# A change to a kernel

A Trainium2 kernel in raw Bass. Each change is traced through the code before it is run; then its result is given, and at the end why.

## The inputs

From the reference program:

~~~python
kernel_name = 'mk_decoder_postln_d1_seqx_r4_9b294b'
~~~

The reference program's inputs, by name, type and shape:

~~~text
x: float32 [4, 512, 256]
ctx_1024: float32 [4, 512, 256]
mask_Bx1x1xS2_ff0: float32 [4, 1, 1, 512]
L0_attn_Wq: float32 [256, 256]
L0_attn_bq: float32 [256]
L0_attn_Wk: float32 [256, 256]
L0_attn_bk: float32 [256]
L0_attn_Wv: float32 [256, 256]
L0_attn_bv: float32 [256]
L0_attn_Wg: float32 [256, 1]
L0_attn_bg: float32 [1]
L0_xattn_Wq: float32 [256, 256]
L0_xattn_bq: float32 [256]
L0_xattn_Wk: float32 [256, 256]
L0_xattn_bk: float32 [256]
L0_xattn_Wv: float32 [256, 256]
L0_xattn_bv: float32 [256]
L0_xattn_Wo: float32 [256, 256]
L0_xattn_bo: float32 [256]
L0_ffn_clip_x: float32 [1]
L0_ffn_clip_down: float32 [1]
L0_ffn_w_gate: float32 [704, 256]
L0_ffn_w_up: float32 [704, 256]
L0_ffn_w_down: float32 [256, 704]
~~~

## The kernel

This version passes the check below. Parts that the changes do not touch are left out, as marked.

~~~python
import math
from contextlib import ExitStack
import numpy as np
import concourse.bass as bass
from concourse import mybir
F32 = mybir.dt.float32
BF16 = mybir.dt.bfloat16
F16 = mybir.dt.float16
I32 = mybir.dt.int32
ALU = mybir.AluOpType
ACT = mybir.ActivationFunctionType
AX = mybir.AxisListType
P = 128
B, S, H = 4, 512, 256
NH, DH = 16, 16
I = 704
HC = H // P
CH = NH // HC
NT = S // P
GH = 4
NG = NH // GH
TG = GH * NT
VC = 32
IT = -(-I // P)
ISZ = [min(P, I - P * i) for i in range(IT)]
PARTS = 3
# ... lines 27 to 33 stand in the diff
DVE_LAG, ACT_LAG, POOL_LAG = 2, 0, 1
NP = 8
QMAX = 127.0
MAGIC = 12582912.0
LN_SHIFT = 43
EPS = 1e-5
LOW = -3.0e38
# ... lines 41 to 47 stand in the diff
        self.items = [[] for _ in range(TG)]
def expand(task):
    what, rest = task[0], task[1:]
    if what in ("q", "k"):
# ... lines 52 to 55 left out
    if what == "gate":
        return [("gate", *rest, 0), ("gates", *rest), ("diagonals", *rest), ("gate", *rest, 1), ("reach", *rest)]
    if what == "pens":
# ... lines 59 to 63 left out
    if what == "ln1":
# ... lines 65 to 80 left out
    return job[0] in ("q", "k", "v", "wo") or job[0] == "gate" and job[2] == 0
def make_plan():
    groups = [("s", 0, g) for g in range(NG)]
# ... lines 84 to 87 left out
    def add(group=None, tasks=(), at=(), fetch=(), stacks=None):
        p1 = None if group is None else groups.index(group)
        last = steps[-1] if steps else None
        if stacks is None:
            stacks = [p1 + 1] if p1 is not None and p1 + 1 < len(groups) else []
        s = Step(p1, last and last.p1, last and last.shift, last and last.p2, list(fetch), list(stacks))
        if s.shift is not None:
            at = [(0, ("shift", s.shift)), (5, ("m", s.shift)), (6, ("load_m", s.shift))] + list(at)
        if s.norm is not None:
            at = [(2, ("last_context", s.norm)), (2, ("oT", s.norm)),
                  (4, ("norm", s.norm))] + list(at)
        for slot, job in at:
            s.items[slot].append(job)
        for lo, hi, task in tasks:
            jobs, after = expand(task), lo
            for k, job in enumerate(jobs):
                slot = max(after, min(hi, lo + k * (hi - lo + 1) // len(jobs)))
                if job[0] in BANK_JOBS:
                    near = [i for i in (LONG_SLOTS if long_job(job) else QUIET_SLOTS)
                            if slot <= i <= slot + 1 and not any(j[0] in BANK_JOBS for j in s.items[i])]
                    slot = near[0] if near else slot
                    after = min(slot + 1, TG - 1)
                s.items[slot].append(job)
        for slot in range(1, TG):
            if any(job[0] in BANK_JOBS for job in s.items[slot - 1]):
                continue
            s.items[slot - 1] += [("half", *job) for job in s.items[slot] if long_job(job)]
# ... lines 115 to 131 stand in the diff
        add(("s", b, 1), tasks=[(0, 10, ("k", "c", b - 1)), (7, 15, ("lpB", b))])
        add(("s", b, 2), tasks=[(6, 14, ("v", "c", b - 1))]
            + ([(0, 6, ("gate", b + 1)), (8, 15, ("pens", b + 1, (0,)))] if more else []))
        add(("s", b, 3), fetch=[("cT", b)] + ([] if more else [("weights", 0)]), tasks=[(0, 9, ("wo", b - 2)), (12, 15, ("ln2", b - 2))])
        if more:
            add(("c", b - 1, 0), fetch=[("xres", b)], tasks=[(0, 15, ("pens", b + 1, (1, 2)))])
            add(("c", b - 1, 1), tasks=[(2, 13, ("q", "s", b + 1)), (0, 15, ("pens", b + 1, (3,)))])
            add(("c", b - 1, 2), tasks=[(0, 10, ("k", "s", b + 1)), (8, 15, ("residual", b))])
            add(("c", b - 1, 3), at=[(0, ("ln", b + 1))], tasks=[(5, 14, ("v", "s", b + 1)), (2, 13, ("ln1", b))])
        else:
            add(("c", b - 1, 0), fetch=[("xres", b), ("weights", 1)], tasks=[(2, 13, ("k", "c", b)), (2, 15, ("wprep", 0))])
            add(("c", b - 1, 1), tasks=[(2, 15, ("wprep", 1))])
            add(("c", b - 1, 2), tasks=[(7, 10, ("residual", b)), (13, 15, ("ln1", b))])
            add(("c", b - 1, 3), tasks=[(0, 4, ("q", "c", b)), (14, 14, ("x1bias", b))])
    add(("c", B - 1, 0), fetch=[("weights", 2)])
    add(("c", B - 1, 1), at=[(13, ("v", "c", B - 1, 0))])
    add(("c", B - 1, 2), at=[(4, ("v", "c", B - 1, 1))], tasks=[(8, 15, ("wo", B - 2))])
    add(("c", B - 1, 3), tasks=[(4, 12, ("ln2", B - 2))])
    add(tasks=[(2, 12, ("wprep", 2))])
    add()
    add(tasks=[(8, 15, ("wo", B - 1)), (15, 15, ("ln2", B - 1))])
    return groups, steps
PEN_OPS = 7
PROLOGUE = [("gate", 0, 0), ("gates", 0), ("diagonals", 0)] \
    + [("q", "s", 0, 0), ("middle", "q", "s", 0, 0), ("low", "q", "s", 0, 0),
       ("k", "s", 0, 0), ("middle", "k", "s", 0, 0), ("low", "k", "s", 0, 0),
       ("gate", 0, 1), ("reach", 0),
       ("q", "s", 0, 1), ("middle", "q", "s", 0, 1), ("low", "q", "s", 0, 1),
       ("k", "s", 0, 1), ("middle", "k", "s", 0, 1), ("low", "k", "s", 0, 1)] \
    + expand(("pens", 0, range(NT))) + [("ln", 0), ("own_rows",)]
BANK_JOBS = ("q", "k", "v", "gate", "lpB", "x1T", "c2T", "wo", "wturn", "m", "norm")
def every_job(steps):
    return PROLOGUE + [job for s in steps for slot in s.items for job in slot]
def decoder_layer(nc, a, out):
    groups, steps = make_plan()
# ... lines 167 to 170 left out
    def last_self(b):
        return groups.index(("s", b, NG - 1))
    def last_cross(b):
        return groups.index(("c", b, NG - 1))
    with ExitStack() as whole:
        def sem(name):
            return whole.enter_context(nc.semaphore(name))
        ps = whole.enter_context(nc.psum_tensor("ps", [P, 8, 512], F32))
# ... lines 179 to 184 stand in the diff
        ident_b = sb("ident_b", [P, P], BF16)
        ident_h = sb("ident_h", [P, P], F16)
        ones_f = sb("ones_f", [P, P], F32)
# ... lines 188 to 205 left out
        att = ExitStack()
        W = {n: sb("w_" + n, [P, HC, H], F32, att) for n in ("qs", "ks", "vs", "qc", "kc", "vc", "o")}
        wg = sb("wg", [P, HC], F32, att)
        bg = sb("bg", [P, 1], F32, att)
        bias_qk = sb("bias_qk", [P, 4, HC], F32, att)
        bias_v = {w: sb("bias_v" + w, [P, H], F32, att) for w in "sc"}
# ... lines 212 to 219 stand in the diff
        cT = sb("cT", [P, HC, S], F32, att)
        proj = sb("proj", [P, 2, S], F32, att)
        rest = sb("rest", [P, S], F32, att)
        parts = sb("parts", [P, 2, PARTS, S], BF16, att)
# ... lines 224 to 230 left out
        lp = sb("lp", [P, NT, S], F32, att)
# ... lines 232 to 235 left out
        probs = sb("probs", [P, NP, S], F32, att)
        unused = sb("unused", [P, 2, S], BF16, att)
        mx = sb("mx", [P, 2, NT, GH], F32, att)
        mrest = sb("mrest", [P, NT, GH], F32, att)
        mparts = sb("mparts", [P, NT, PARTS, GH], BF16, att)
        own_rows = sb("own_rows", [VC, GH], BF16, att)
        mT = sb("mT", [PARTS * GH, S], BF16, att)
        oT = sb("oT", [P, S], F32, att)
        rsum = sb("rsum", [P, NT, GH], F32, att)
        ctxt = {w: sb("ctx_" + w, [P, NT, H], F32, att) for w in "sc"}
# ... lines 246 to 252 stand in the diff
            + [V["s"][:, :, :, :].rearrange("p a b c -> p (a b c)")]
        w_raw = [r[:, 0:IT * H].rearrange("p (a b) -> p a b", a=IT) for r in w_raws[0:2]]
        att.close()
        ffn = ExitStack()
        h_all = sb("h_all", [P, IT, B * S], F32, ffn)
        h_int = sb("h_int", [P, IT, B * S], BF16, ffn)
        xq = sb("xq", [P, FT, H], BF16, ffn)
        xqT = sb("xqT", [P, HC, B * S], BF16, ffn)
        x_round = sb("x_round", [P, FT, H], F32, ffn)
        silu = sb("silu", [P, SILUS, 512], F32, ffn)
        ups = sb("ups", [P, 2, 512], F32, ffn)
        y = sb("y", [P, TC, NT, H], F32, ffn)
# ... lines 265 to 271 stand in the diff
        side_full = [sem("side_bank_full0"), sem("side_bank_full1")]
        side_free = [sem("side_bank_free0"), sem("side_bank_free1")]
        parts_made = [sem("parts_made0"), sem("parts_made1")]
# ... lines 275 to 277 left out
        stack_loaded = [sem(f"stack_loaded{i}") for i in range(RING)]
# ... lines 279 to 283 left out
        max_done = sem("max_done")
        own_rows_made = sem("own_rows_made")
# ... lines 286 to 300 left out
        var_made = sem("variances_made")
        rstd_made = sem("inverse_deviations_made")
# ... lines 303 to 310 stand in the diff
        table_ready = sem("silu_table_loaded")
        f_bank = sem("ffn_maxima_moved")
# ... lines 313 to 331 left out
        def bank(u):
            return ps[:, SIDE_BANKS[u % 2], :]
# ... lines 334 to 347 left out
        def norms_of(kind, b):
            return [unit[("norm", groups.index((kind, b, g)))] for g in range(NG)]
# ... lines 350 to 352 left out
        def multiplied(n, kt):
            before_n = sum(k == "s" for k, _, _ in groups[:n])
            return GH * (len(MUL_KT) * before_n + MUL_KT.index(kt) + 1)
        slots = [(s, i) for s in steps for i in range(TG)]
        def slots_behind(lag):
            for k in range(len(slots) + lag):
                s, i = slots[k] if k < len(slots) else (None, None)
                before_s, before_i = slots[k - lag] if k >= lag else (None, None)
# ... lines 361 to 368 stand in the diff
            return sum(by_pool(i) for i in range(n))
        def hidden(eng, n):
# ... lines 371 to 376 left out
        def _(sp):
            def rows(w):
                return w.rearrange("(c p) n -> p c n", p=P)
            for what, pairs in (("gate", [(xT[:, 0, :, :], rows(a["xT"][0])), (wg[:, :], a["Wg"]), (bg[:, :], a["bg"])]),
                                ("qk", [(W["qs"][:, :, :], rows(a["Wqs"])), (bias_qk[:, :, :], a["bqk"]),
                                        (W["ks"][:, :, :], rows(a["Wks"]))]),
                                ("v", [(W["vs"][:, :, :], rows(a["Wvs"])), (bias_v["s"][:, :], a["bvs"])])):
                for dst, src in pairs:
                    sp.dma_start(dst, src).then_inc(loaded[what], 16)
            def store_parts(jobs):
                for job in jobs:
                    if job[0] == "low":
                        what, kind, b, c = job[1:]
                        w = qk_at[job[1:]]
                        sp.wait_ge(parts_made[w % 2], w // 2 + 1)
                        sp.dma_start(parts_d[(what, kind)][b, c].rearrange("a d h n -> (d h) a n"),
                                     parts[:, w % 2, :, :]).then_inc(parts_stored[w % 2], 16)
            def load_stack(n):
                kind, b, g = groups[n]
                for x in "qk":
                    w = qk_at[(x, kind, b, g // 2)]
                    sp.wait_ge(parts_stored[w % 2], 16 * (w // 2 + 1))
                if n >= RING:
                    sp.wait_ge(exp_scores, TG * (n - RING + 1))
                slot, h = n % RING, GH * (g % 2)
                q_rows = parts_d[("q", kind)][b, g // 2, :, :, h:h + GH, :].rearrange("a d h n -> (a d) h n")
                for lo, hi in ((0, 3), (3, 5), (5, 6)):
                    sp.dma_start(QS[lo * DH:hi * DH, slot, :, :], q_rows[0:(hi - lo) * DH, :, :])\
                        .then_inc(stack_loaded[slot], 16)
                for part, (lo, hi) in enumerate(((0, 3), (3, 5), (5, 6))):
                    k_rows = parts_d[("k", kind)][b, g // 2, part, :, h:h + GH, :]
# ... lines 408 to 413 stand in the diff
            store_parts([job for job in PROLOGUE if job not in first])
            load_stack(1)
            def load_weight(n):
                src = a[("w_gate", "w_up", "w_down")[n]]
                if n == 2:
                    for c in range(HC):
                        sp.dma_start(w_raws[2][:, c * I:(c + 1) * I], src[c * P:(c + 1) * P, :])\
                            .then_inc(w_loaded[n], 16)
                else:
                    sp.dma_start(w_raw[n][:, 0:IT - 1, :], rows(src[0:P * (IT - 1), :])).then_inc(w_loaded[n], 16)
                    sp.dma_start(w_raw[n][0:ISZ[-1], IT - 1, :], src[P * (IT - 1):I, :]).then_inc(w_loaded[n], 16)
            def fetch(what, b):
                if what == "xT":
                    if b >= 2:
                        used(sp, *units_of(("v", "s", b - 2)))
                    sp.dma_start(xT[:, b % 2, :, :], rows(a["xT"][b])).then_inc(loaded["xT"], 16)
                elif what == "cT":
                    if b:
                        used(sp, *units_of(("v", "c", b - 1)))
                    sp.dma_start(cT[:, :, :], rows(a["cT"][b])).then_inc(loaded["cT"], 16)
                elif what == "xres":
                    if b >= 2:
                        sp.wait_ge(x2_made, b - 1)
                    sp.dma_start(x1[:, b % 2, :, :], a["x"][b].rearrange("(t p) n -> p t n", p=P))\
                        .then_inc(loaded[f"xres{b % 2}"], 16)
                elif what == "keys":
                    for dst, src in ((W["kc"][:, :, :], rows(a["Wkc"])), (W["vc"][:, :, :], rows(a["Wvc"])),
                                     (bias_v["c"][:, :], a["bvc"])):
                        sp.dma_start(dst, src).then_inc(loaded["keys"], 16)
                elif what == "queries":
                    for dst, src in ((W["qc"][:, :, :], rows(a["Wqc"])), (W["o"][:, :, :], rows(a["Wo"])),
# ... lines 445 to 456 stand in the diff
                        used(sp, *units_of(("lpB", B - 1)))
                        sp.wait_ge(lp_made, B)
                    elif n == 1:
                        used(sp, *units_of(("lpB", B - 1)))
                        sp.wait_ge(max_done, TG * (last_self(B - 1) + 1))
                    else:
                        sp.wait_ge(pv_done, NT * (last_self(B - 1) + 1))
# ... lines 464 to 469 stand in the diff
                    store_parts(jobs)
                for n in s.stacks:
                    load_stack(n)
                for what, b in s.fetch:
                    fetch(what, b)
                if not urgent:
                    store_parts(jobs)
            for tc in range(TC):
                sp.wait_ge(y_made, tc + 1)
                sp.dma_start(out[tc * 512:(tc + 1) * 512, :].rearrange("(t p) n -> p t n", p=P),
                             y[:, tc, :, :]).then_inc(out_stored[tc % 2], 16)
            sp.wait_ge(out_stored[0], 16 * (TC // 2))
            sp.wait_ge(out_stored[1], 16 * (TC // 2))
        @block.gpsimd
        def _(pool):
# ... lines 485 to 493 left out
            const(g.memset(minus_one[:, :], -1.0))
            const(g.iota(dist[:, :], pattern=[[-1, 2 * S - P]], base=S - P, channel_multiplier=1))
# ... lines 496 to 502 stand in the diff
            const(g.tensor_copy(ident_b[:, :], ident_f[:, :]))
            const(g.tensor_copy(ident_h[:, :], ident_f[:, :]))
# ... lines 505 to 508 left out
            def inverse_deviation():
# ... lines 510 to 513 left out
                link(g.tensor_scalar(rstd[:, k, :], mv[:, k, :, 1], EPS, None, ALU.add))
                g.tensor_tensor(rstd[:, k, :], rstd[:, k, :], minus_half[:, :], ALU.pow).then_inc(rstd_made, 1)
            def link(ins):
                nonlocal chain
                chain += 1
                ins.then_inc(pool_step, 1)
                pool.wait_ge(pool_step, chain)
            def multiply(n, i):
                T = TG * n + i
                kt = i // GH
                if groups[n][2] == 0 and i % GH == 0:
                    used(pool, unit[("lpB", groups[n][1], kt)])
                pool.wait_ge(exp_done, T + 1)
                g.tensor_tensor(probs[:, T % NP, :], probs[:, T % NP, :], penT[:, MUL_KT.index(kt), :], ALU.mult)\
                    .then_inc(pen_applied, 1)
            def shift(n):
                pool.wait_ge(max_done, TG * (n + 1))
# ... lines 531 to 539 left out
            def do(job):
# ... lines 541 to 556 left out
                elif job[0] == "x1bias":
                    used(pool, *[unit[("x1T", job[1], c)] for c in range(HC)])
                    pool.wait_ge(loaded["queries"], 16 * 3)
                    rows = x1[:, job[1] % 2, :, :]
# ... lines 561 to 569 left out
            for n in range(IT * TC):
                if by_pool(n):
                    it, tc, m, k = n // TC, n % TC, ISZ[n // TC], pools(n)
                    pool.wait_ge(up_made, k + 1)
                    g.tensor_tensor(h_all[0:m, it, tc * 512:(tc + 1) * 512], ups[0:m, k % 2, :],
                                    silu[0:m, n % SILUS, :], ALU.mult).then_inc(h_pool_made, 1)
            for tc in range(TC):
                if tc == 0:
                    pool.wait_ge(y_scaled, tc + 1)
                    rows = y[:, tc, :, :]
                    g.tensor_tensor(rows, rows, x2[:, NT * tc:NT * tc + NT, :], ALU.add).then_inc(y_summed, 1)
# ... lines 581 to 585 left out
                g.tensor_tensor(shift_y[:, k, :], mv[:, k, :, 0], rstd[:, k, :], ALU.mult).then_inc(pool_step, 1)
                chain += 1
                pool.wait_ge(pool_step, chain)
                g.tensor_tensor(shift_y[:, k, :], shift_y[:, k, :], minus_one[:, :], ALU.mult).then_inc(shift_y_made, 1)
        @block.scalar
        def _(act):
            s_ = nc.scalar
            def copy_out(dst, src, u):
                return s_.activation(dst, src, ACT.Copy).then_inc(side_free[u % 2], 1)
            def do(job):
# ... lines 596 to 598 left out
                if what in ("q", "k"):
                    kind, b, c = job[1:]
# ... lines 601 to 606 left out
                    for dst in (proj[:, w % 2, :], parts[:, w % 2, 0, :]):
                        ins = s_.activation(dst, bank(u), ACT.Identity, bias=bias_qk[:, col, c:c + 1],
                                            scale=SCALE if what == "q" else 1.0)
                    ins.then_inc(side_free[u % 2], 1)
                elif what == "middle":
                    w = qk_at[job[1:]]
                    act.wait_ge(rest_made, w + 1)
                    s_.activation(parts[:, w % 2, 1, :], rest[:, :], ACT.Copy).then_inc(middle_made, 1)
# ... lines 615 to 623 left out
                elif what == "reach":
# ... lines 625 to 627 left out
                    s_.activation(reach[:, :], w_col[:, :], ACT.Exp, scale=math.log(S - 2.0)).then_inc(reach_exp, 1)
                elif what == "ln":
                    b = job[1]
                    act.wait_ge(pen_made, b + 1)
                    if b:
                        act.wait_ge(max_done, TG * (last_self(b - 1) + 1))
                        used(act, *units_of(("lpB", b - 1))[2:])
                    s_.activation(lp[:, :, :], pen[:, :, :], ACT.Ln, scale=2.0 ** LN_SHIFT).then_inc(lp_made, 1)
                elif what == "lpB":
                    b, kt = job[1:]
                    if b:
                        if kt in MUL_KT:
                            act.wait_ge(pen_applied, multiplied(last_self(b - 1), kt))
                        else:
                            act.wait_ge(exp_scores, TG * last_self(b - 1) + GH * (kt + 1))
                    if kt in MUL_KT:
                        s_.activation(penT[:, MUL_KT.index(kt), :], bank(u), ACT.Copy, scale=2.0 ** LN_SHIFT)\
                            .then_inc(side_free[u % 2], 1)
                    else:
                        s_.activation(lpT_hi[:, log_kt.index(kt), :], bank(u), ACT.Copy).then_inc(lp_hi_made, 1)
# ... lines 648 to 651 left out
                elif what == "m":
                    n = job[1]
                    if n:
                        act.wait_ge(shift_loaded, 16 * n)
                    copy_out(mT[:, :], bank_bf(u)[0:PARTS * GH, 0:S], u)
# ... lines 657 to 663 stand in the diff
                    act.wait_ge(pv_done, NT * (n + 1))
                    if n:
                        full(act, unit[("norm", n - 1)])
                    s_.activation(oT[:, :], ps[:, PV_BANK, :], ACT.Copy).then_inc(o_copied, 1)
                elif what == "wturn":
# ... lines 669 to 673 left out
                    elif i == 1:
                        s_.activation(downT[:, 4, :], bank_bf(u)[:, 0:H], ACT.Copy)
                        copy_out(downT[0:ISZ[5], 5, :], bank_bf(u)[0:ISZ[5], H:2 * H], u)
            def exponential(n, i):
                kind, b, g = groups[n]
                T = TG * n + i
# ... lines 680 to 689 stand in the diff
                do(job)
            for s, i, items in slots_behind(ACT_LAG):
                if s is not None and s.p2 is not None:
# ... lines 693 to 695 left out
            act.wait_ge(loaded["masks"], 16 * 2)
            s_.activation(sig[:, :], clips[:, :], ACT.Exp, scale=-1.0).then_inc(f_exp, 1)
            act.wait_ge(f_exp, 1)
            s_.activation(table_call[:, :], clips[:, :], ACT.Silu).then_inc(table_ready, 1)
            def take_x(c):
                act.wait_ge(xq_turned, c + 1)
                s_.activation(xqT[:, :, c * 512:(c + 1) * 512],
                              ps[:, 4 + c, :].bitcast(BF16).rearrange("p (c n) -> p c n", c=HC), ACT.Copy)\
# ... lines 704 to 706 left out
            for n in range(IT * TC):
# ... lines 708 to 713 left out
                s_.activation(silu[0:m, n % SILUS, :], ps[0:m, 2 * (n % 4), :], ACT.Silu, scale=f_scale[0:m, it:it + 1])\
                    .then_inc(silu_made, 1)
                if by_pool(n):
# ... lines 717 to 719 left out
                    s_.activation(ups[0:m, k % 2, :], ps[0:m, 2 * (n % 4) + 1, :], ACT.Copy,
                                  scale=f_scale[0:m, IT + it:IT + it + 1]).then_inc(up_made, 1)
# ... lines 722 to 730 left out
            for tc in range(TC):
                act.wait_ge(shift_y_made, tc + 1)
                act.wait_ge(rstd_made, B * 2 + tc + 1)
                k = (2 * B + tc + 1) % 2
                for t in range(NT):
                    ins = s_.activation(y[:, tc, t, :], y[:, tc, t, :], ACT.Identity,
                                        bias=shift_y[:, k, t:t + 1], scale=rstd[:, k, t:t + 1])
                ins.then_inc(y_made, 1)
        @block.vector
        def _(dve):
# ... lines 741 to 752 left out
            def link(ins):
                leave(ins)
                settle()
            def row_max(n, i):
                kind, b, g = groups[n]
                j, t = i // NT, i % NT
# ... lines 759 to 768 stand in the diff
                full(dve, u)
                if n:
                    used(dve, unit[("norm", n - 1)])
                o = bank(u).rearrange("p (t j d) -> p t j d", t=NT, j=GH)
                link(v.reciprocal(rsum[:, :, :], o[:, :, :, DH]))
                v.tensor_tensor(
                    ctxt[kind][:, :, GH * DH * g:GH * DH * (g + 1)].rearrange("p t (j d) -> p t j d", j=GH),
                    o[:, :, :, 0:DH], rsum[:, :, :].unsqueeze(3).broadcast_to((P, NT, GH, DH)), ALU.mult)\
                    .then_inc(side_free[u % 2], 1)
            def statistics(src, t):
                ins = v.bn_stats(stats[:, t, :], src[:, t, :])
                if t == NT - 1:
                    link(ins)
# ... lines 782 to 786 left out
            def normal(dst, src, t, done):
# ... lines 788 to 790 left out
                ins = v.tensor_scalar(dst, src, mv[:, k, t, 0:1], rstd[:, k, t:t + 1], ALU.subtract, ALU.mult)
                if t == NT - 1:
                    ins.then_inc(done, 1)
            def round_to(dst, src, inverse):
                link(v.tensor_scalar(dst, src, inverse, -QMAX - 1.0, ALU.mult, ALU.max))
# ... lines 796 to 842 left out
            def round_weight(n, i):
# ... lines 844 to 849 left out
                else:
                    cols = slice(i * I, (i + 1) * I)
                    r, dst, inverse = w_raws[2][:, cols], int_rows[:, cols], w_inv[:, i:i + 1]
                    v.tensor_scalar(w_diag[:, i, :], ident_f[:, :], w_scale[:, 2 * IT + i:2 * IT + i + 1], None,
                                    ALU.mult)
                link(round_to(r, r, inverse))
# ... lines 856 to 858 left out
            def do(job):
# ... lines 860 to 862 left out
                if what == "gates":
                    used(dve, unit[("gate", job[1], 0)])
                    link(v.tensor_scalar(z_col[:, :], z_col[:, :], 1.0, None, ALU.add))
                    link(v.reciprocal(z_col[:, :], z_col[:, :]))
                    v.tensor_scalar(w_col[:, :], z_col[:, :], -1.0, 1.0, ALU.mult, ALU.add)\
                        .then_inc(gates_made, 1)
                elif what == "diagonals":
                    if job[1] == 0:
                        dve.wait_ge(consts, 7 + PARTS)
                    for t in range(NT):
                        ins = v.tensor_scalar(pen_a[:, t * P:(t + 1) * P], ident_f[:, :], z_col[:, t:t + 1], None,
                                              ALU.mult)
                    ins.then_inc(diagonals_made, 1)
                elif what == "reach":
                    dve.wait_ge(reach_exp, job[1] + 1)
# ... lines 878 to 890 stand in the diff
                    normalise(job[1])
                elif what == "v":
                    w, b, i = job[1:]
                    full(dve, u)
                    if b == 0:
                        dve.wait_ge(consts, N_CONSTS)
                        dve.wait_ge(loaded["v" if w == "s" else "keys"], 16 * (2 if w == "s" else 3))
# ... lines 898 to 900 left out
                    v.tensor_tensor(V[w][:, 2 * i:2 * i + 2, :, 0:DH],
                                    bank(u).rearrange("p (t h d) -> p t h d", t=2, h=NH),
                                    bias_v[w][:, :].rearrange("p (h d) -> p h d", h=NH).unsqueeze(1)
                                    .broadcast_to((P, 2, NH, DH)), ALU.add).then_inc(side_free[u % 2], 1)
                elif what == "lpB":
# ... lines 906 to 909 left out
                    if b:
                        dve.wait_ge(exp_scores, TG * last_self(b - 1) + GH * (kt + 1))
                    k = log_kt.index(kt)
                    v.tensor_tensor(lpT_lo[:, k, :], bank(u), lpT_hi[:, k, :], ALU.subtract)\
                        .then_inc(side_free[u % 2], 1)
                elif what == "x1sum":
                    b, t = job[1:]
                    if t == 0:
                        dve.wait_ge(loaded[f"xres{b % 2}"], 16 * (b // 2 + 1))
# ... lines 919 to 921 left out
                elif what == "x1stats":
                    statistics(x1[:, job[1] % 2, :, :], job[2])
# ... lines 924 to 934 stand in the diff
                    full(dve, u)
                    rows = x1[:, b % 2, 2 * i:2 * i + 2, :]
                    v.tensor_tensor(rows, bank(u).rearrange("p (t n) -> p t n", t=2), rows, ALU.add)\
# ... lines 938 to 945 left out
                elif what == "x2max":
                    b = job[1]
                    dve.wait_ge(x2_made, b + 1)
                    v.tensor_reduce(amax[:, b:b + 1], x2[:, NT * b:NT * b + NT, :], AX.XY, ALU.max,
# ... lines 950 to 957 left out
            dve.wait_ge(loaded["gate"], 16 * 3)
            v.tensor_scalar(bg[:, :], bg[:, :], -1.0, None, ALU.mult).then_inc(gate_ready, 1)
            dve.wait_ge(consts, 4)
            link(v.tensor_copy(neg_abs[:, :], dist[:, :]))
            link(v.scalar_tensor_tensor(neg_abs[:, :], neg_abs[:, :], -1.0, neg_abs[:, :], ALU.mult, ALU.min))
            dve.wait_ge(loaded["qk"], 16 * 3)
            v.tensor_scalar(bias_qk[:, 0:3:2, :], bias_qk[:, 0:3:2, :], SCALE, None, ALU.mult).then_inc(biases, 1)
# ... lines 965 to 987 left out
            dve.wait_ge(x2_max, B)
            whole_max(slice(0, B), 0, 5)
            def quantise_x(c):
                rows = slice(c * NT, (c + 1) * NT)
                link(round_to(x_round[:, rows, :], x2[:, rows, :], scal[:, 6:7]))
                v.tensor_scalar(xq[:, rows, :], x_round[:, rows, :], -MAGIC, None, ALU.add).then_inc(xq_made, 1)
# ... lines 994 to 998 left out
            v.tensor_scalar(f_scale[0:m, 2 * IT - 1:2 * IT], w_scale[0:m, 2 * IT - 1:2 * IT], scal[0:m, 5:6],
                            None, ALU.mult).then_inc(scales_made, 1)
# ... lines 1001 to 1009 left out
            for n in range(IT * TC):
                it, tc, m = n // TC, n % TC, ISZ[n // TC]
                if not by_pool(n):
                    dve.wait_ge(silu_made, n + 1)
                    v.scalar_tensor_tensor(h_all[0:m, it, tc * 512:(tc + 1) * 512], ps[0:m, 2 * (n % 4) + 1, :],
                                           f_scale[0:m, IT + it:IT + it + 1], silu[0:m, n % SILUS, :],
                                           ALU.mult, ALU.mult).then_inc(h_made, 1)
# ... lines 1017 to 1022 left out
            def round_h(tc):
                for lo, hi in H_GROUPS:
                    rows, cols = ISZ[lo], slice(tc * 512, (tc + 1) * 512)
# ... lines 1026 to 1042 left out
            for tc in range(TC):
                dve.wait_ge(down_full, tc + 1)
                rows = y[:, tc, :, :]
                ins = v.tensor_tensor(rows, ps[:, 2 * tc:2 * tc + 2, :].rearrange("p a (b n) -> p (a b) n", b=2),
# ... lines 1047 to 1058 left out
                else:
                    dve.wait_ge(var_made, 2 * B + tc)
# ... lines 1061 to 1065 left out
        def _(pe):
            mm, tr = nc.tensor.matmul, nc.tensor.transpose
            def do(job):
# ... lines 1069 to 1075 left out
                if what in ("q", "k"):
                    kind, b, c = job[1:]
                    src = (x1T if what == "q" else cT) if kind == "c" else xT[:, b % 2, :, :]
                    if src is x1T:
                        used(pe, *[unit[("x1T", b, k)] for k in range(HC)])
                        pe.wait_ge(loaded["queries"], 16 * 3)
                    elif src is cT:
                        pe.wait_ge(loaded["cT"], 16 * (b + 1))
                        pe.wait_ge(loaded["keys"], 16 * 3)
                    elif not b:
                        pe.wait_ge(loaded["qk"], 16 * 3)
                    else:
                        pe.wait_ge(loaded["xT"], 16 * b)
# ... lines 1089 to 1093 left out
                elif what == "v":
                    kind, b, i = job[1:]
                    if kind == "c":
                        pe.wait_ge(loaded["cT"], 16 * (b + 1))
                    products(u, i, cT if kind == "c" else xT[:, b % 2, :, :], W["v" + kind], halves)
                elif what == "gate":
                    b, i = job[1:]
                    if b and i == 0:
                        pe.wait_ge(loaded["xT"], 16 * b)
# ... lines 1103 to 1140 left out
                elif what == "wturn":
# ... lines 1142 to 1155 left out
                    else:
                        for c in range(HC):
                            ins = mm(bank(u)[:, c * P:(c + 1) * P], ones_f[:, :], w_diag[:, c, :],
# ... lines 1159 to 1164 left out
            def products(u, i, src, w, halves):
                for tt in halves:
                    for k in range(HC):
                        ins = mm(bank(u)[:, tt * H:(tt + 1) * H], src[:, k, (2 * i + tt) * P:(2 * i + tt + 1) * P],
                                 w[:, k, :], start=k == 0, stop=k == HC - 1)
                if 1 in halves:
# ... lines 1171 to 1181 stand in the diff
                kt, j, slot, T = i // GH, i % GH, n % RING, TG * n + i
# ... lines 1183 to 1189 stand in the diff
                if T >= 3:
                    pe.wait_ge(exp_done, T - 2)
                o = ps[:, EXP_BANKS[T % 3], :]
                ins = mm(o, KS[0:SM, slot, j, kt * P:(kt + 1) * P], QS[0:SM, slot, j, :],
                         start=True, stop=not logged)
                if logged:
                    k = log_kt.index(kt)
                    mm(o, ident_h[:, :], lpT_hi[:, k, :], start=False, stop=False)
                    ins = mm(o, ident_h[:, :], lpT_lo[:, k, :], start=False, stop=True)
                ins.then_inc(exp_scores, 1)
            def context(n, kt):
                kind, b, g = groups[n]
# ... lines 1202 to 1204 left out
                used(pe, unit[("v", kind, b, kt // 2)])
                T = TG * n + GH * kt
                if kind == "s" and kt in MUL_KT:
                    pe.wait_ge(pen_applied, multiplied(n, kt))
                else:
                    pe.wait_ge(exp_done, T + GH)
                for j in range(GH):
                    ins = mm(ps[VC * j:VC * (j + 1), PV_BANK, :], V[kind][:, kt, GH * g + j, :],
                             probs[:, (T + j) % NP, :], start=kt == 0, stop=kt == NT - 1)
                ins.then_inc(pv_done, 1)
            pe.wait_ge(loaded["gate"], 16 * 3)
            for job in PROLOGUE:
                do(job)
            pe.wait_ge(loaded["v"], 16 * 2)
# ... lines 1219 to 1231 left out
            def move_max(which):
                pe.wait_ge(f_top, 2 * which + 1)
                tr(ps[0:1, 6, 0:P], scal[:, 1:2], ident_f[:, :]).then_inc(f_bank, 1)
                pe.wait_ge(f_top, 2 * which + 2)
                mm(ps[:, 7, 0:1], ones_f[0:1, :], scal[0:1, 4:5], start=True, stop=True).then_inc(f_bank, 1)
# ... lines 1237 to 1263 left out
            for tc in range(TC):
                pe.wait_ge(h_clipped, len(H_GROUPS) * (tc + 1))
                for q in range(NT):
                    o = ps[:, 2 * tc + q // 2, (q % 2) * H:(q % 2 + 1) * H]
                    for it in range(IT):
                        m = ISZ[it]
                        col = (NT * tc + q) * P
                        ins = mm(o, h_int[0:m, it, col:col + P], downT[0:m, it, :], start=it == 0, stop=it == IT - 1)
                ins.then_inc(down_full, 1)
H_GROUPS = ((0, 3), (3, IT - 1), (IT - 1, IT))
N_CONSTS = 12 + PARTS
def kernel(**inputs):
    import concourse.bacc as bacc
    from concourse.bass_utils import run_bass_kernel_spmd
    x = np.asarray(inputs["x"])
    ctx = np.asarray(inputs["ctx_1024"])
    mask = np.asarray(inputs["mask_Bx1x1xS2_ff0"])
    get = {k: np.asarray(v) for k, v in inputs.items()}
    def by_dim(w):
        return w.reshape(*w.shape[:-1], HC, CH, DH).swapaxes(-1, -2).reshape(w.shape)
    def on_rows(w):
        return np.broadcast_to(w, (P, w.shape[-1]))
    def by_partition(w):
        return w.reshape(-1, P).T
    arrays = {
        "x": x, "xT": x.transpose(0, 2, 1), "cT": ctx.transpose(0, 2, 1),
        "Wqs": by_dim(get["L0_attn_Wq"]), "Wks": by_dim(get["L0_attn_Wk"]), "Wvs": get["L0_attn_Wv"],
        "Wqc": by_dim(get["L0_xattn_Wq"]), "Wkc": by_dim(get["L0_xattn_Wk"]), "Wvc": get["L0_xattn_Wv"],
        "Wo": get["L0_xattn_Wo"], "Wg": by_partition(get["L0_attn_Wg"][:, 0]),
        "bg": on_rows(get["L0_attn_bg"]),
# ... lines 1294 to 1301 stand in the diff
    nc = bacc.Bacc("TRN2", target_bir_lowering=False, num_devices=1)
    args, sent = {}, {}
    for name, v in arrays.items():
        v = np.ascontiguousarray(v)
        sent[f"in_{name}"] = v
        args[name] = nc.dram_tensor(f"in_{name}", v.shape, mybir.dt.from_np(v.dtype), kind="ExternalInput").ap()
    out = nc.dram_tensor("out", (B * S, H), F32, kind="ExternalOutput").ap()
    decoder_layer(nc, args, out)
    r = run_bass_kernel_spmd(nc, [sent], core_ids=[0])
    return r.results[0]["out"].reshape(B, S, H)
~~~

## The check

Each version is built for the chip and then run in the instruction-level simulator with its race detector on. The run must end, and the outputs must be finite and agree with the reference within bounds. A version can fail by a data race, a semaphore race, a deadlock, NaN or inf, wrong values, a read of memory that it has not written, or a refusal by the build. The simulator fills memory that was never written with NaN and refuses most reads of bytes that still belong to an earlier tile.

## Change 1, to the kernel above

~~~diff
--- before.py
+++ after.py
@@ -27,7 +27,8 @@
 SPLIT_Q = (0, 1, 2, 0, 1, 0)
 SPLIT_K = (0, 0, 0, 1, 1, 2)
 SK = len(SPLIT_Q) * DH
-SM = SK + PARTS * GH
+SX = SK + PARTS
+SM = SX + PARTS * GH
 SILUS = 4
 RING = 4
 MUL_KT = (0, 2)
@@ -41,7 +42,7 @@
 SCALE = 1.0 / math.sqrt(DH)
 FT = B * S // P
 TC = B * S // 512
-STACK_DMAS = 2 * PARTS
+STACK_DMAS = 2 * PARTS + 1
 class Step:
     def __init__(self, p1, shift, p2, norm, fetch, stacks):
         self.p1, self.shift, self.p2, self.norm, self.fetch, self.stacks = p1, shift, p2, norm, fetch, stacks
@@ -115,17 +116,17 @@
         steps.append(s)
     add(("s", 0, 0), stacks=[2, 3], fetch=[("xT", 1)],
         tasks=[(1, 4, ("v", "s", 0)), (6, 15, ("lpB", 0))])
-    add(("s", 0, 1), stacks=[], fetch=[("keys", 0), ("cT", 0)], tasks=[(0, 5, ("gate", 1)), (4, 15, ("q", "s", 1)), (7, 15, ("pens", 1, (0,)))])
-    add(("s", 0, 2), stacks=[], fetch=[("queries", 0), ("xres", 0)], tasks=[(1, 11, ("k", "s", 1)), (0, 15, ("pens", 1, (1, 2)))])
-    add(("s", 0, 3), at=[(14, ("ln", 1))], fetch=[("mask", 0), ("xres", 1)], tasks=[(0, 13, ("pens", 1, (3,)))])
-    add(("s", 1, 0), fetch=[("masks", 1)], tasks=[(1, 11, ("k", "c", 0)), (8, 14, ("v", "c", 0))])
+    add(("s", 0, 1), stacks=[], fetch=[("mask", 0), ("keys", 0), ("cT", 0)], tasks=[(0, 5, ("gate", 1)), (4, 15, ("q", "s", 1)), (7, 15, ("pens", 1, (0,)))])
+    add(("s", 0, 2), at=[(10, ("mask_parts",))], stacks=[], fetch=[("queries", 0), ("xres", 0)], tasks=[(1, 11, ("k", "s", 1)), (0, 15, ("pens", 1, (1, 2)))])
+    add(("s", 0, 3), at=[(14, ("ln", 1))], fetch=[("xres", 1)], tasks=[(0, 13, ("pens", 1, (3,)))])
+    add(("s", 1, 0), tasks=[(1, 11, ("k", "c", 0)), (8, 14, ("v", "c", 0))])
     add(("s", 1, 1), at=[(4, ("lpB", 1, 0)), (8, ("lpB", 1, 1)), (12, ("lpB", 1, 2)), (13, ("v", "s", 1, 0))])
     add(("s", 1, 2), at=[(0, ("lpB", 1, 3)), (4, ("v", "s", 1, 1))], fetch=[("xT", 2)], tasks=[(6, 9, ("residual", 0)), (12, 15, ("ln1", 0))])
-    add(("s", 1, 3), at=[(15, ("mask_col",))], tasks=[(1, 6, ("q", "c", 0)), (7, 8, ("mask", 0)), (8, 14, ("gate", 2))])
+    add(("s", 1, 3), tasks=[(1, 6, ("q", "c", 0)), (8, 14, ("gate", 2))])
     add(("c", 0, 0), fetch=[("cT", 1)], tasks=[(0, 15, ("pens", 2, (0, 1)))])
     add(("c", 0, 1), tasks=[(2, 13, ("q", "s", 2)), (0, 15, ("pens", 2, (2, 3)))])
     add(("c", 0, 2), tasks=[(0, 10, ("k", "s", 2)), (8, 15, ("residual", 1))])
-    add(("c", 0, 3), at=[(0, ("ln", 2))], tasks=[(5, 14, ("v", "s", 2)), (15, 15, ("mask", 1)), (0, 0, ("x1bias", 0)), (2, 13, ("ln1", 1))])
+    add(("c", 0, 3), at=[(0, ("ln", 2))], tasks=[(5, 14, ("v", "s", 2)), (0, 0, ("x1bias", 0)), (2, 13, ("ln1", 1))])
     for b in range(2, B):
         more = b < B - 1
         add(("s", b, 0), tasks=[(1, 12, ("q", "c", b - 1)), (14, 14, ("x1bias", b - 1))], fetch=[("xT", b + 1)] if more else [])
@@ -179,6 +180,7 @@
         MAX_BANKS, EXP_BANKS, PV_BANK, SIDE_BANKS = (0, 1), (2, 3, 4), 5, (6, 7)
         parts_d = {(x, w): nc.dram_tensor(f"parts_{x}{w}", (B, HC, PARTS, DH, CH, S), BF16, kind="Internal").ap()
                    for x in "qk" for w in "sc"}
+        mask_d = nc.dram_tensor("mask_d", (B + 1, PARTS, S), BF16, kind="Internal").ap()
         def sb(name, shape, dt, ctx=whole):
             return ctx.enter_context(nc.sbuf_tensor(name, shape, dt))
         ident_f = sb("ident_f", [P, P], F32)
@@ -212,8 +214,8 @@
         bias_o = sb("bias_o", [P, H], F32, att)
         dist = sb("dist", [P, 2 * S - P], I32, att)
         neg_abs = sb("neg_abs", [P, 2 * S - P], F32, att)
-        mask_row0 = sb("mask_row0", [P, S], F32, att)
-        mask_col = sb("mask_col", [P, B, NT], F32, att)
+        mask_f = sb("mask_f", [B + 1, S], F32, att)
+        mask_parts = sb("mask_parts", [B + 1, PARTS, S], BF16, att)
         QS = sb("QS", [P, RING, GH, S], BF16, att)
         KS = sb("KS", [P, RING, GH, S], BF16, att)
         xT = sb("xT", [P, 2, HC, S], F32, att)
@@ -246,7 +248,6 @@
         x1 = sb("x1", [P, 2, NT, H], F32, att)
         x1T = sb("x1T", [P, HC, S], F32, att)
         c2T = sb("c2T", [P, HC, S], F32, att)
-        mask_rest = sb("mask_rest", [P, B - 1, S], F32, att)
         w_int = neg_abs[:, 0:IT * H // 2].bitcast(BF16).rearrange("p (a b) -> p a b", a=IT)
         w_diag = dist[:, 0:H].bitcast(F32).rearrange("p (c n) -> p c n", c=HC)
         w_raws = [t[:, :, :].rearrange("p a b -> p (a b)") for t in (pen, lp)] \
@@ -265,7 +266,8 @@
         f_scale = sb("f_scale", [P, 2 * IT], F32, ffn)
         out_row = sb("out_row", [P, H], F32, ffn)
         ffn.close()
-        loaded = {n: sem("loaded_" + n) for n in ("gate", "qk", "v", "keys", "queries", "masks", "xT", "cT", "xres0", "xres1", "mask0", "mask1")}
+        loaded = {n: sem("loaded_" + n) for n in ("gate", "qk", "v", "keys", "queries", "masks", "xT", "cT", "xres0", "xres1")}
+        mask_stored = sem("mask_parts_stored")
         w_loaded = [sem(f"ffn_weight_loaded{n}") for n in range(3)]
         consts = sem("consts_made")
         biases = sem("biases_scaled")
@@ -303,8 +305,7 @@
         x1_biased = sem("x1_biased")
         x2_made = sem("x2_made")
         x2_max = sem("x2_max_taken")
-        mask_made = sem("mask_scaled")
-        mask_col_made = sem("mask_columns_scaled")
+        mask_made = sem("mask_parts_made")
         w_quantised = sem("weight_quantised")
         f_top = sem("ffn_maxima")
         f_exp = sem("clip_exp")
@@ -361,8 +362,8 @@
                 yield s, i, before_s.items[before_i] if before_s else []
         def units_of(t):
             return [unit[job] for job in expand(t) if job in unit]
-        def mask_row(b):
-            return mask_rest[:, b - 1, :] if b else mask_row0[:, :]
+        def stacked(n):
+            return 16 * (STACK_DMAS * (n // RING + 1) - 1)
         def by_pool(n):
             return n % 3 == 2
         def pools(n):
@@ -408,6 +409,11 @@
                     sp.dma_start(KS[lo * DH:hi * DH, slot, :, :],
                                  k_rows.unsqueeze(0).broadcast_to((hi - lo, DH, GH, S)))\
                         .then_inc(stack_loaded[slot], 16)
+                if n >= RING:
+                    sp.wait_ge(mask_stored, 16)
+                    m_rows = mask_d[b if kind == "c" else B, :, :]
+                    sp.dma_start(KS[SK:SX, slot, :, :], m_rows.unsqueeze(1).broadcast_to((PARTS, GH, S)))\
+                        .then_inc(stack_loaded[slot], 16)
             first = [job for job in PROLOGUE if job[-1] == 0]
             store_parts(first)
             load_stack(0)
@@ -445,12 +451,8 @@
                                      (bias_o[:, :], a["bo"])):
                         sp.dma_start(dst, src).then_inc(loaded["queries"], 16)
                 elif what == "mask":
-                    sp.dma_start(mask_row0[:, :], a["mask_rows"][0]).then_inc(loaded["mask0"], 16)
-                elif what == "masks":
-                    sp.dma_start(mask_col[:, :, :], a["mask_col"]).then_inc(loaded["masks"], 16)
+                    sp.dma_start(mask_f[:, :], a["mask"]).then_inc(loaded["masks"], 16)
                     sp.dma_start(clips[:, :], a["clips"]).then_inc(loaded["masks"], 16)
-                    sp.dma_start(mask_rest[:, :, :], a["mask_rows"][1:B].rearrange("b p n -> p b n"))\
-                        .then_inc(loaded["mask1"], 16)
                 else:
                     n = b
                     if n == 0:
@@ -464,6 +466,9 @@
                     load_weight(n)
             for s in steps:
                 jobs = [job for slot in s.items for job in slot]
+                if s.p1 == RING - 1:
+                    sp.wait_ge(mask_made, 3)
+                    sp.dma_start(mask_d, mask_parts[:, :, :]).then_inc(mask_stored, 16)
                 urgent = any(("low", x, groups[n][0], groups[n][1], groups[n][2] // 2) in jobs
                              for n in s.stacks for x in "qk")
                 if urgent:
@@ -496,7 +501,7 @@
             const(g.memset(own_rows[:, :], 0.0))
             for part in range(PARTS):
                 const(g.affine_select(out=own_rows[:, :], in_=own_rows[:, :], compare_op=ALU.not_equal, fill=1.0,
-                                      base=-GH * part, pattern=[[-1, GH]], channel_multiplier=1))
+                                      base=-PARTS - GH * part, pattern=[[-1, GH]], channel_multiplier=1))
             const(g.memset(ident_f[:, :], 0.0))
             const(g.affine_select(out=ident_f[:, :], in_=ident_f[:, :], compare_op=ALU.not_equal, fill=1.0,
                                   base=0, pattern=[[-1, P]], channel_multiplier=1))
@@ -657,7 +662,7 @@
                 elif what == "load_m":
                     n = job[1]
                     used(act, unit[("m", n)])
-                    act.dma_start(QS[SK:SM, n % RING, :, :], mT[:, :].unsqueeze(1).broadcast_to((PARTS * GH, GH, S)))\
+                    act.dma_start(QS[SX:SM, n % RING, :, :], mT[:, :].unsqueeze(1).broadcast_to((PARTS * GH, GH, S)))\
                         .then_inc(shift_loaded, 16)
                 elif what == "oT":
                     n = job[1]
@@ -680,10 +685,7 @@
                 act.wait_ge(exp_scores, T + 1)
                 if i % GH == 0 and T >= NP:
                     act.wait_ge(pv_done, (T - NP) // GH + 1)
-                if kind == "c" and i == 0:
-                    act.wait_ge(mask_col_made, 1)
-                bias = mask_col[:, b, i // GH:i // GH + 1] if kind == "c" else 0.0
-                s_.activation(probs[:, T % NP, :], ps[:, EXP_BANKS[T % 3], :], ACT.Exp, bias=bias)\
+                s_.activation(probs[:, T % NP, :], ps[:, EXP_BANKS[T % 3], :], ACT.Exp)\
                     .then_inc(exp_done, 1)
             act.wait_ge(gate_ready, 1)
             for job in PROLOGUE:
@@ -759,10 +761,13 @@
                 if kind == "s" and g == 0 and i == 0:
                     dve.wait_ge(lp_made, b + 1)
                 dve.wait_ge(max_scores, TG * n + i + 1)
-                v.tensor_tensor_reduce(out=unused[:, i % 2, :], in0=ps[:, MAX_BANKS[i % 2], :],
-                                       in1=lp[:, t, :] if kind == "s" else mask_row(b),
-                                       scale=1.0, scalar=LOW, op0=ALU.add, op1=ALU.max,
-                                       accum_out=mx[:, n % 2, t, j:j + 1]).then_inc(max_done, 1)
+                scores, top = ps[:, MAX_BANKS[i % 2], :], mx[:, n % 2, t, j:j + 1]
+                if kind == "s":
+                    ins = v.tensor_tensor_reduce(out=unused[:, i % 2, :], in0=scores, in1=lp[:, t, :],
+                                                 scale=1.0, scalar=LOW, op0=ALU.add, op1=ALU.max, accum_out=top)
+                else:
+                    ins = v.tensor_reduce(top, scores, AX.X, ALU.max)
+                ins.then_inc(max_done, 1)
             def normalise(n):
                 kind, b, g = groups[n]
                 u = unit[("norm", n)]
@@ -878,13 +883,18 @@
                     v.tensor_scalar(reach[:, :], reach[:, :], 2.0, None, ALU.add).then_inc(reach_made, 1)
                 elif what == "own_rows":
                     dve.wait_ge(consts, 5 + PARTS)
+                    v.memset(QS[SK:SX, :, :, :], 1.0).then_inc(own_rows_made, 1)
                     v.tensor_copy(KS[SK:SK + VC, :, :, :].rearrange("p r j n -> p j r n"),
                                   own_rows[:, :].unsqueeze(2).unsqueeze(3).broadcast_to((VC, GH, RING, S)))\
                         .then_inc(own_rows_made, 1)
-                elif what == "mask_col":
+                elif what == "mask_parts":
                     dve.wait_ge(loaded["masks"], 16 * 2)
-                    v.tensor_scalar(mask_col[:, :, :], mask_col[:, :, :], -1000000000.0, None, ALU.mult)\
-                        .then_inc(mask_col_made, 1)
+                    link(v.tensor_scalar(mask_f[:, :], mask_f[:, :], -1000000000.0, None, ALU.mult))
+                    for part in range(PARTS):
+                        v.tensor_copy(mask_parts[:, part, :], mask_f[:, :]).then_inc(mask_made, 1)
+                        if part < PARTS - 1:
+                            dve.wait_ge(mask_made, part + 1)
+                            link(v.tensor_tensor(mask_f[:, :], mask_f[:, :], mask_parts[:, part, :], ALU.subtract))
                 elif what == "pen":
                     penalty(*job[1:])
                 elif what == "norm":
@@ -924,11 +934,6 @@
                 elif what == "x1":
                     b, t = job[1:]
                     normal(x1[:, b % 2, t, :], x1[:, b % 2, t, :], t, x1_made)
-                elif what == "mask":
-                    dve.wait_ge(loaded[f"mask{job[1]}"], 16)
-                    rows = mask_rest[:, :, :] if job[1] else mask_row0[:, :]
-                    v.tensor_scalar(rows, rows, -1000000000.0, None, ALU.mult).then_inc(mask_made, 1)
-                    dve.wait_ge(mask_made, job[1] + 1)
                 elif what == "wo":
                     b, i = job[1:]
                     dve.wait_ge(x1_biased, b + 1)
@@ -1171,11 +1176,12 @@
                     ins.then_inc(side_full[u % 2], 1)
             def max_tile(n, i):
                 j, t, slot = i // NT, i % NT, n % RING
+                K = SX if groups[n][0] == "c" else SK
                 if i == 0:
-                    pe.wait_ge(stack_loaded[slot], 16 * STACK_DMAS * (n // RING + 1))
+                    pe.wait_ge(stack_loaded[slot], stacked(n))
                 if TG * n + i >= 2:
                     pe.wait_ge(max_done, TG * n + i - 1)
-                mm(ps[:, MAX_BANKS[i % 2], :], QS[0:SK, slot, j, t * P:(t + 1) * P], KS[0:SK, slot, j, :],
+                mm(ps[:, MAX_BANKS[i % 2], :], QS[0:K, slot, j, t * P:(t + 1) * P], KS[0:K, slot, j, :],
                    start=True, stop=True).then_inc(max_scores, 1)
             def exp_tile(n, i):
                 kind, b, g = groups[n]
@@ -1183,7 +1189,7 @@
                 if i == 0:
                     pe.wait_ge(shift_loaded, 16 * (n + 1))
                     if n == 0:
-                        pe.wait_ge(own_rows_made, 1)
+                        pe.wait_ge(own_rows_made, 2)
                 logged = kind == "s" and kt not in MUL_KT
                 if logged and g == 0 and j == 0:
                     used(pe, unit[("lpB", b, kt)])
@@ -1294,8 +1300,7 @@
         "bqk": np.stack([by_partition(by_dim(get[n])) for n in
                          ("L0_attn_bq", "L0_attn_bk", "L0_xattn_bq", "L0_xattn_bk")], axis=1),
         "bvs": on_rows(get["L0_attn_bv"]), "bvc": on_rows(get["L0_xattn_bv"]), "bo": on_rows(get["L0_xattn_bo"]),
-        "mask_rows": np.broadcast_to(mask.reshape(B, 1, S), (B, P, S)),
-        "mask_col": mask.reshape(B, NT, P).transpose(2, 0, 1),
+        "mask": np.concatenate([mask.reshape(B, S), np.zeros((1, S), mask.dtype)]),
         "clips": np.broadcast_to(np.concatenate([get["L0_ffn_clip_x"], get["L0_ffn_clip_down"]]), (P, 2)),
         "w_gate": get["L0_ffn_w_gate"], "w_up": get["L0_ffn_w_up"], "w_down": get["L0_ffn_w_down"],
     }
~~~

### Trace

1. Hunks in order.
 - Constants: SX = SK+PARTS = 96+3 = 99, SM = 99+12 = 111, STACK_DMAS = 7.
 - Plan: `("mask", 0)` fetch moves to step ("s",0,1). A new job `("mask_parts",)` sits at slot 10 of ("s",0,2). The jobs "mask" and "mask_col" and the fetch "masks" go.
 - DRAM `mask_d` (5,3,512) bf16. SBUF `mask_f` [5,512] and `mask_parts` [5,3,512] replace `mask_row0`, `mask_col` and `mask_rest`.
 - Semaphores: `mask_stored` new, `mask_made` repurposed, `mask_col_made`, mask0 and mask1 gone.
 - `stacked(n)` replaces the stack wait count and `mask_row` goes. load_stack gains a seventh DMA for n >= RING, into KS[96:99].
 - Fetch "mask" loads mask_f and clips. The SP step loop stores mask_d at p1 == 3.
 - own_rows base moves by PARTS. load_m writes QS[99:111]. The Exp bias is removed.
 - row_max splits by kind. own_rows gains a memset of QS[96:99]. The mask_parts job is added and the mask job removed.
 - max_tile takes K = 99 for "c". exp_tile waits own_rows_made 2. The host arrays change.

2. Row layout. Does KS still line up with QS after the move by three? `base=-PARTS - GH * part, pattern=[[-1, GH]], channel_multiplier=1` fills where p = 3+4·part+j, so part 0 has p 3..6 and part 2 has p 11..14, below VC = 32. Copied to KS[96:128], these are partitions 99..110. load_m writes mT rows 0..11 to QS[99:111], the same partitions. Rows 0..2 of own_rows stay zero from its memset, so KS[96:99] starts at 0 in all four slots, and QS[96:99] is 1.0. Both start at partition 96, and K = 99 or 111 is within 128.

3. Stack counts. Slot 0 receives n = 0 (6 DMAs), then n = 4, 8, ..., 28 (7 each). `stacked(0)` = 16·(7−1) = 96 = 16·6. `stacked(4)` = 16·13 = 208 = 16·(6+7). `stacked(28)` = 16·55 = 880 = 16·(6+49). Exact at first, middle and last. Can increments of the next load satisfy an earlier wait? load_stack(n) waits `exp_scores, TG * (n - RING + 1)`, and the PE passed max_tile's wait for group n−4 before issuing those exp tiles, so each wait sees only complete sets. The Trainium skill's DMA page warns against two in-flight transfers on one semaphore when a partial count is awaited; here the full total of everything outstanding is awaited.

4. KS[96:99] rewritten by DMA. Is the DVE copy into KS[96:128, all slots] ordered before it? exp_tile 0 waits `own_rows_made, 2`; both DVE instructions increment it, so 2 means both finished. load_stack(4) waits exp_scores >= 16, which comes from PE instructions after that wait. Readers of the slot are max_tile(n−4) and exp_tile(n−4), and exp_scores for group n−4 follows both in PE order; matmuls complete in program order. The edge holds.

5. QS[96:99] ones. First read is exp_tile 0 (K = 111), after own_rows_made 2. max_tile for "c" first reads them at n = 8, later on PE. Nothing rewrites them: the stack DMAs stop at partition 96 and load_m starts at 99. Nothing unwritten is read.

6. mask_d producer chain. SP at step p1 = 1 issues mask_f and clips: `loaded["masks"]` reaches 32. DVE waits `16 * 2`, scales through link, then:
 - part 0 copy gives mask_made 1, wait 1, linked subtract;
 - part 1 copy gives 2, wait 2, linked subtract;
 - part 2 copy gives 3.
 Every read after write on this engine has a semaphore, as the Vector page demands. SP at p1 == 3 waits `mask_made, 3`, stores, and each mask load waits `mask_stored, 16`. Only the step ("s",0,3) has p1 = 3, so there is exactly one store. ACT's later wait of `loaded["masks"]` for 32 is still met, with clips included.

7. Could SP's new wait deadlock? DVE reaches the job in step 2, slot 10, with lag 2. Before it DVE needs max tiles of group 2; stacks 2 and 3 are loaded in SP step 0. The ("q","s",1) and ("k","s",1) jobs need xT 1 (fetched in step 0) and parts stores, which SP performs in steps 1 and 2. The only stack loaded at step 3 is 4, after the mask store. Nothing DVE needs before slot 10 lies behind the SP wait. Closed by the order of the step loop.

8. Do any steps still wait for removed things? ACT's `mask_col_made` wait went with its bias; mask0, mask1 and `mask_row` have no remaining printed users. `("masks", 1)` left the plan, so it cannot fall into the weights `else`. ("mask_parts",) is a one-element tuple like ("own_rows",) and is not in BANK_JOBS, so unit numbers stand. The opening lines of each `do` are left out.

9. Values. For "c", groups 8..11 load `mask_d[0]`; for "s", row B, the appended zeros. So a slot that held a cross mask is cleared before a self group: n = 16 (("s",2,0) before c1, by the plan) gets row 4. Self groups 0..3 see the zeros from own_rows. Zeros times −1e9 give −0, harmless.
 - Three bf16 parts carry 24 bits, so −1e9·mask is recovered essentially exactly, summed in fp32 in PSUM.
 - The max and exp now use the same masked score. In exp the mask is indexed by key: kt selects KS columns as the stationary operand, so output partitions are keys and the mask follows the key, as the former per-partition bias did. In max, KS is moving and its columns are keys. Both agree.

10. New operands. `tensor_reduce(top, scores, AX.X, ALU.max)` reads one PSUM bank [128,512] and writes SBUF [128,1] fp32; legal, with an argument order matching the printed x2max call. The fp32-minus-bf16 tensor_tensor has both inputs starting at partition 0, so the two-quadrant hang does not arise. The stored and broadcast shapes match: [5,3,512] to the same, and [3,4,512] to KS[96:99, slot]. The last dimension is contiguous. No DMA casts: mask feeds an F32 tile as before, the parts are bf16 on both sides.

11. Space and overlays. att loses 2048+64+6144 bytes and gains 2048+3072, so it shrinks. Tensors after the masks move up by roughly 1 KiB·3, and the ffn tensors overlay different att neighbours. ffn writes come after x2_max of all batches, behind the last wo, hence behind all att reads on PE; dist and neg_abs, holding w_diag and w_int, precede the masks and do not move. The mask_parts bytes were read by a DMA whose semaphore gates the stack loads, so later overwriting is ordered too.

12. Weighing. No fault was found. The riskiest access is the DMA into KS[SK:SX] over rows DVE filled and PE still reads; `sp.wait_ge(exp_scores, TG * (n - RING + 1))` together with `pe.wait_ge(own_rows_made, 2)` closes it. The remaining doubt is in left-out lines, such as other users of the stack count or the overlay. The forecast is that the version passes.

Verdict before the run: it passes the check (chance of passing: 88 in 100).

### Result

The version passed the check. It also gave the right result on a Trainium2 chip.

## Why change 1 passed

A near version deadlocked:

~~~text
DeadlockException: Deadlock detected!
simulate(): machine quiescent with 8 timeline(s) still parked — deadlock:
  Core 0: SP waits for an instruction of its own.
  Core 0: SP is stuck at I-127 (DMACopy, kernel.py:415): mask_parts_stored (Sem110) is 0 and must be >= 16. SP I-147 (DMACopy, kernel.py:471) would add 16, but comes 14 instructions after this wait, on the same engine.
  Core 0: PE is stuck at I-5839 (EventSemaphore, just before kernel.py:1184): stack_loaded0 (Sem126) is 192 and must be >= 208. SP I-127 (DMACopy, kernel.py:415) would add 16, but SP is stuck at it; 42 more instructions would add to it.
[cut]
~~~

From that version to this one:

~~~diff
--- before.py
+++ after.py
@@ -117,8 +117,8 @@
     add(("s", 0, 0), stacks=[2, 3], fetch=[("xT", 1)],
         tasks=[(1, 4, ("v", "s", 0)), (6, 15, ("lpB", 0))])
-    add(("s", 0, 1), stacks=[], fetch=[("keys", 0), ("cT", 0)], tasks=[(0, 5, ("gate", 1)), (4, 15, ("q", "s", 1)), (7, 15, ("pens", 1, (0,)))])
-    add(("s", 0, 2), stacks=[], fetch=[("queries", 0), ("xres", 0)], tasks=[(1, 11, ("k", "s", 1)), (0, 15, ("pens", 1, (1, 2)))])
+    add(("s", 0, 1), stacks=[], fetch=[("mask", 0), ("keys", 0), ("cT", 0)], tasks=[(0, 5, ("gate", 1)), (4, 15, ("q", "s", 1)), (7, 15, ("pens", 1, (0,)))])
+    add(("s", 0, 2), at=[(10, ("mask_parts",))], stacks=[], fetch=[("queries", 0), ("xres", 0)], tasks=[(1, 11, ("k", "s", 1)), (0, 15, ("pens", 1, (1, 2)))])
     add(("s", 0, 3), at=[(14, ("ln", 1))], fetch=[("xres", 1)], tasks=[(0, 13, ("pens", 1, (3,)))])
-    add(("s", 1, 0), at=[(8, ("mask_parts",))], fetch=[("mask", 0)], tasks=[(1, 11, ("k", "c", 0)), (8, 14, ("v", "c", 0))])
+    add(("s", 1, 0), tasks=[(1, 11, ("k", "c", 0)), (8, 14, ("v", "c", 0))])
     add(("s", 1, 1), at=[(4, ("lpB", 1, 0)), (8, ("lpB", 1, 1)), (12, ("lpB", 1, 2)), (13, ("v", "s", 1, 0))])
     add(("s", 1, 2), at=[(0, ("lpB", 1, 3)), (4, ("v", "s", 1, 1))], fetch=[("xT", 2)], tasks=[(6, 9, ("residual", 0)), (12, 15, ("ln1", 0))])
@@ -467,5 +467,5 @@
             for s in steps:
                 jobs = [job for slot in s.items for job in slot]
-                if s.p1 == RING + 1:
+                if s.p1 == RING - 1:
                     sp.wait_ge(mask_made, 3)
                     sp.dma_start(mask_d, mask_parts[:, :, :]).then_inc(mask_stored, 16)
~~~

The mask rows of the K stack pass through DRAM. For every group from 4 on, `load_stack` executes `sp.wait_ge(mask_stored, 16)` after its six other DMAs and before its mask DMA, and only the store of `mask_d`, on the same SP queue, can meet that wait. Group 4 is loaded in step ("s", 0, 3), whose `p1` is 3. `if s.p1 == RING - 1:` puts the store in that same step, ahead of the `for n in s.stacks` loop.

The store's own wait, `mask_made` at 3, must also be reachable without stack 4. It is: `("mask",0)` is fetched at `p1` 1, and `("mask_parts",)` runs at slot 10 of step ("s", 0, 2), during group 2's max tiles.

The near version had `RING + 1`, so the store stood in the step with `p1` 5. SP parked at I-127 waiting for `mask_parts_stored`, and the store I-147 came 14 instructions later on SP. PE saw `stack_loaded0` at 192 = 16·(6+6) and needed 208 = 16·13: only the mask DMA of group 4 was missing.

Its fetch and job in ("s", 1, 0) had to move too. A store at `p1` 3 with the job still at `p1` 4 would wait on work that needs stack 4 (not run).

The deciding rule is from the code and the message: SP executes its waits in program order.

The trace in hindsight. The forecast was right. Step 7 decided it: it asked whether SP's wait could deadlock, and closed it with "The only stack loaded at step 3 is 4, after the mask store". Step 3's 208 for group 4 is the value in the message.

Step 9 is false in "n = 16 (("s",2,0) before c1, by the plan) gets row 4". By the plan's order ("s",2,0) is n = 12 and gets row 4; n = 16 is ("c",1,0) and gets `mask_d[1]`. The conclusion there, that self groups reload zeros, still holds.

Step 11's overlay argument rested partly on left-out lines, as did step 8 on the openings of each `do`. The pass settles both for the simulator's check, and the chip result was right.

To carry over. When a change adds a store and a dependent load on one in-order issuing queue, find the first load that waits for the store and check that the store precedes it there. Then check that the store's own producer can finish without that load.
